# A change to a kernel

A Trainium2 kernel in raw Bass. Each change is traced through the code before it is run; then its result is given, and at the end why.

## The inputs

The reference program's inputs, by name, type and shape:

~~~text
L0_attn_a_x: float32 [8, 1024, 256]
L0_attn_a_Wqkv: float32 [256, 768]
L0_attn_a_bqkv: float32 [768]
L0_attn_a_Wout: float32 [256, 256]
L0_attn_a_bout: float32 [256]
L0_attn_a_Wgate: float32 [256, 256]
L0_attn_a_bgate: float32 [256]
L0_attn_a_pos_bias: float32 [40, 16]
L0_attn_b_W1: float32 [256, 768]
L0_attn_b_b1: float32 [768]
L0_attn_b_W2: float32 [256, 256]
L0_attn_b_b2: float32 [256]
L0_ffn_gate_w: float32 [32, 256]
L0_ffn_gate_b: float32 [32]
L0_ffn_w1: float32 [32, 257, 1024]
L0_ffn_w2: float32 [32, 1025, 256]
~~~

## The kernel

This version passes the check below. Parts that the changes do not touch are left out, as marked.

~~~python
from contextlib import ExitStack
import concourse.bass as bass
from concourse import mybir
P = 128
F32 = mybir.dt.float32
BF16 = mybir.dt.bfloat16
ALU = mybir.AluOpType
ACT = mybir.ActivationFunctionType
AX = mybir.AxisListType
B, N, D = 8, 1024, 256
NT = N // P
KD = D // P
H, HD = 16, 16
G, HG = 4, 4
PARTS = 3
PART_PAIRS = ((0, 0), (1, 1), (2, 0), (0, 1), (1, 0), (0, 2))
QK_ROWS = len(PART_PAIRS) * HD
ALL_ROWS = QK_ROWS + PARTS
NE, HE, TOPK = 32, 1024, 8
EPS = 1e-5
NEG = -1e30
LOWEST = -3e38
# ... lines 23 to 35 left out
    first, second = count(1), count(2)
# ... lines 37 to 46 left out
def layer_norm_stats(dve, act_sem, dve_sem, stats, mv, std, rstd):
    done = 0
    for t in range(B * NT):
        dve.bn_aggr(mv[:, t, :], stats[:, t, :]).then_inc(dve_sem, 1)
    done += B * NT
    dve.wait_ge(dve_sem, done)
    dve.tensor_scalar(std[:, :], mv[:, :, 1], EPS, None, ALU.add).then_inc(dve_sem, 1)
    done += 1
    dve.wait_ge(act_sem, 1)
    dve.reciprocal(rstd[:, :], std[:, :]).then_inc(dve_sem, 1)
    return done
STATS_STEPS = B * NT + 1
# ... lines 59 to 99 left out
        for n, step in enumerate(steps):
# ... lines 101 to 105 left out
    first = [("z", 0, 0), ("zt", 0, 0), ("z", 0, 1), ("zt", 0, 1)] + projection("q", 0, 0) + projection("k", 0, 0)
# ... lines 107 to 110 left out
    seq = []
# ... lines 112 to 137 left out
    for step in seq:
        out.append(step)
        if step[0] in "qk":
            out += waiting
            waiting = division(*step)
        elif waiting and (step[0] in ("S", "mx", "v", "zt", "ot") or step[0] == "PV" and step[4] in (3, 7)):
# ... lines 144 to 151 left out
def band_attention(nc, x, x_sb, stats, ident, w, scratch):
    BY_TOKEN, BY_RESIDUE = 4, 3
    seq = band_schedule()
# ... lines 155 to 159 left out
        for step in seq:
            if step[0] in kinds:
                total[name] = nth[name, step] = total.get(name, 0) + 1
    for step in seq:
# ... lines 164 to 170 left out
    def before(b, g, back=1):
        n = b * G + g - back
        return divmod(n, G) if n >= 0 else None
    with ExitStack() as ctx:
        sb = lambda name, shape, dt=F32: ctx.enter_context(nc.sbuf_tensor("a_" + name, shape, dt))
        sem = lambda name: ctx.enter_context(nc.semaphore("a_" + name))
        wqk = sb("wqk", [P, 2, KD, H, HD])
        wv = sb("wv", [P, KD, D])
        wout = sb("wout", [P, KD, D])
        wgate = sb("wgate", [P, KD, D])
        bqk = sb("bqk", [P, 2, 2])
        row_home = sb("row_home", [AT_ROWS + HG * PARTS, 2, N], BF16)
        bias_rows = row_home[0:PARTS, 0, 0:3 * D].rearrange("a (n d) -> a n d", n=3)
        ones_rows = row_home[0:PARTS, 1, 0:P]
        neg_rows = row_home[AT_ROWS:AT_ROWS + HG * PARTS, :, :]
        ident16 = sb("ident16", [P, P], BF16)
# ... lines 187 to 191 left out
        mv = sb("mv", [P, B * NT, 2])
        rstd = sb("rstd", [P, B * NT])
        std = sb("std", [P, B * NT])
        V_BIAS, GATE_BIAS, OUT_BIAS = range(3)
# ... lines 196 to 218 left out
        outT_ps = ctx.enter_context(nc.psum_tensor("a_outT_ps", [P, N], F32))
        x_loaded = [sem(f"x_loaded{n}") for n in range(B // 2)]
        norm_steps, std_ready, bias_in = sem("norm_steps"), sem("std_ready"), sem("bias_in")
# ... lines 222 to 226 left out
        with ExitStack() as setup:
            ssb = lambda name, shape, dt=F32: setup.enter_context(nc.sbuf_tensor("a_" + name, shape, dt))
            ssem = lambda name: setup.enter_context(nc.semaphore("a_" + name))
# ... lines 230 to 232 left out
            row = ssb("row", [1, 3, D])
            row_parts = ssb("row_parts", [1, PARTS, 3, D], BF16)
            picked = ssb("picked", [P, 8, 2])
            weights_in, rows_in, ident_made, line_steps, lines_moved, row_steps = (
                ssem(n) for n in ("weights_in", "rows_in", "ident_made", "line_steps", "lines_moved", "row_steps"))
            n_loads = 2 * KD + 4 + 3
            n_lines = 4 + 1 + len(NEAR) + 2 * len(FAR)
            with nc.Block() as block:
                @block.sync
                def _(sp):
                    def quarter(n):
                        sp.dma_start(x_sb[:, 2 * n * NT:2 * (n + 1) * NT, :],
                                     x[2 * n:2 * n + 2].rearrange("b (i p) d -> p (b i) d", p=P)).then_inc(x_loaded[n], 16)
                    quarter(0)
                    with nc.allow_non_contiguous_dma(reason="heads' weights and biases, loaded once"):
                        for m in range(2):
                            for kd in range(KD):
                                sp.dma_start(wqk[:, m, kd, :, :], w["qkv"][kd * P:(kd + 1) * P, m * D:(m + 1) * D].rearrange(
                                    "p (h d) -> p h d", d=HD)).then_inc(weights_in, 16)
                            for half in range(2):
                                lo = m * D + half * P
                                sp.dma_start(bqk[:, m, half:half + 1], w["bqkv"][lo:lo + P].rearrange("(p a) -> p a", a=1)
                                             ).then_inc(weights_in, 16)
                    sp.dma_start(wv[:, :, :], w["qkv"][:, 2 * D:3 * D].rearrange("(k p) n -> p k n", p=P)).then_inc(weights_in, 16)
                    sp.dma_start(wout[:, :, :], w["out"].rearrange("(k p) n -> p k n", p=P)).then_inc(weights_in, 16)
                    sp.dma_start(wgate[:, :, :], w["gate"].rearrange("(k p) n -> p k n", p=P)).then_inc(weights_in, 16)
                    for n, line in enumerate((w["bqkv"][2 * D:3 * D], w["bgate"], w["bout"])):
                        sp.dma_start(row[:, n, :], line.rearrange("(a n) -> a n", a=1)).then_inc(rows_in, 16)
                    for n in range(1, B // 2):
                        quarter(n)
                    sp.wait_ge(row_steps, 6)
                    sp.dma_start(bias_rows[:, :, :], row_parts[0:1, :, :, :]).then_inc(rows_in, 16)
                    sp.wait_ge(weights_in, 16 * n_loads)
                    sp.wait_ge(rows_in, 64)
                @block.gpsimd
                def _(pool):
                    pool.memset(ident[:, :], 0.0).then_inc(ident_made, 1)
                    pool.memset(ident16[:, :], 0.0).then_inc(ident_made, 1)
                    pool.wait_ge(ident_made, 2)
                    for eye in (ident, ident16):
                        pool.affine_select(out=eye[:, :], in_=eye[:, :], compare_op=ALU.not_equal, fill=1.0, base=0,
                                           pattern=[[-1, P]], channel_multiplier=1).then_inc(ident_made, 1)
                    pool.memset(ones_rows[:, :], 1.0)
                    pool.memset(v_near[:, :, :, :], 0.0)
                    pool.memset(v_far[:, :, :], 0.0)
                    pool.memset(v_stage[:, :, :, :], 1.0).then_inc(ident_made, 1)
                    pool.wait_ge(ident_made, 5)
                    for stack in k_near + k_far:
                        pool.memset(stack[QK_ROWS:ALL_ROWS, :, :], 1.0)
                @block.scalar
                def _(act):
                    with nc.allow_non_contiguous_dma(reason="640 biases, transposed"):
                        act.dma_start(pos[:, :], w["pos_bias"].rearrange("o h -> h o")).then_inc(lines_moved, 16)
                    act.wait_ge(line_steps, n_lines)
                    for kind, (rows, line) in enumerate(((BLK, LINE_N), (RES, LINE_F))):
                        for lines, name in ((line_k, "line_k"), (line_q, "line_q")):
                            act.dma_start(scratch[f"{name}{kind}"].ap(), lines[kind][:, :].unsqueeze(1).to_broadcast([H, rows, line])
                                          ).then_inc(lines_moved, 16)
                    act.wait_ge(lines_moved, 80)
                    for kind, (rows, line) in enumerate(((BLK, LINE_N), (RES, LINE_F))):
                        for tile, name in ((bias_k[:, :, kind, :], "line_k"), (bias_q[kind][:, :, :], "line_q")):
                            windows = bass.AP(scratch[f"{name}{kind}"].ap().tensor, rows - 1, [[line - 1, rows], [rows * line, H], [1, 64]])
                            for lo in range(0, P, rows):
                                act.dma_start(tile[lo:lo + rows, :, :], windows).then_inc(bias_in, 16)
                    act.wait_ge(norm_steps, 2 * NT + 1)
                    act.activation(std[:, 0:2 * NT], std[:, 0:2 * NT], ACT.Sqrt).then_inc(std_ready, 1)
# ... lines 299 to 349 left out
        filled, taken_dve, taken_act = (sem(n) for n in ("filled", "taken_dve", "taken_act"))
# ... lines 351 to 366 left out
        with nc.Block() as block:
# ... lines 368 to 447 left out
            def _(pe):
# ... lines 449 to 459 left out
                def products(dst, rows, h, left, right, ahead, start):
                    for blk in range(N // BLK):
                        i, c = divmod(blk, 4)
                        lo = BLK * blk - (0 if ahead else BLK)
                        first, last = max(lo, 0), min(lo + 64, N)
# ... lines 465 to 473 left out
                def quarter(dst, kind, b, part, n):
# ... lines 475 to 479 left out
                    weights, bias = {"v": (wv, V_BIAS), "gate": (wgate, GATE_BIAS), "op": (wout, OUT_BIAS)}[kind]
                    to = dst[:, n * D:(n + 1) * D]
                    for kd in range(KD):
                        tokens = flatT[:, (n * KD + kd) * P:(n * KD + kd + 1) * P] if kind == "op" else \
# ... lines 484 to 780 left out
DEPTH = 3
# ... lines 782 to 785 left out
def dense_schedule():
    def projections(b, half):
        out = []
        for which in "qk":
            out += [(which, b, half)] + [(step, b, half, which) for step in ("part0", "rest1", "part1", "part2", "spill")]
        return out
    def tokens(b):
        return [step for i4 in range(2) for step in (("z", b, i4), ("zt", b, i4))]
    def values(b):
        return [("v", b, i4) for i4 in range(2)]
    def beat_units(kind, b, g):
        return [(kind, b, g, u, h) for u in range(UNITS) for h in range(HG if u < 4 else HG // 2)]
    def maxima(b, g):
        out = [[] for _ in range(BEATS)]
        units = beat_units("mx", b, g)
        for n, step in enumerate(units):
            out[n * (BEATS - 5) // len(units)].append(step)
        out[BEATS - 5].append(("mred", b, g))
        out[BEATS - 3] += [("mt", b, g), ("mrow", b, g)]
        return out
# ... lines 806 to 816 left out
    def others(b, g):
        out = [[] for _ in range(BEATS)]
        def put(steps, first, every=1):
# ... lines 820 to 823 left out
        elif b:
            put(outputs(b - 1), 4)
            put([("stats", b - 1, i4) for i4 in range(2)], 14)
        if b < B - 1:
            if g == 0:
                put(tokens(b + 1), 10)
            if g in (1, 3):
                put(projections(b + 1, g // 2), 5)
# ... lines 832 to 840 stand in the diff
            ahead, after = divmod(b * G + g + 2, G), divmod(b * G + g + 1, G)
            beside = others(b, g)
            tops = maxima(*after) if after[0] < B else [[]] * BEATS
            if ahead[0] < B:
                seq.append(("stack",) + ahead)
            for n, step in enumerate(beat_units("S", b, g)):
# ... lines 847 to 850 left out
                for _ in range((h > 0) if u < 4 else 1 + h):
                    if left:
                        seq.append(left.pop(0))
                        if seq[-1][3] == UNITS - 1:
                            seq.append(("ote",) + seq[-1][1:3])
                seq += tops[n] + beside[n]
# ... lines 857 to 862 stand in the diff
    BY_ACT = ("S", "zt", "v", "at")
    nth, total = {}, {}
    for name, kinds in {"filled": BY_DVE + BY_ACT, "taken_dve": BY_DVE, "taken_act": BY_ACT, "qk": ("q", "k"), **{kind: (kind,) for kind in (
            "S", "PV", "ote", "z", "mred", "part0", "rest1", "part1", "part2", "mrow")}}.items():
        for step in seq:
            if step[0] in kinds:
                total[name] = nth[name, step] = total.get(name, 0) + 1
    for step in seq:
# ... lines 871 to 876 left out
    def before(b, g, back=1):
# ... lines 878 to 881 left out
    last_pieces = {}
# ... lines 883 to 960 stand in the diff
        parts = [sb(f"parts{m}", [P, PARTS, N], BF16) for m in range(2)]
        q_stack = [sb(f"q_stack{n}", [ALL_ROWS, HG, N], BF16) for n in range(DEPTH)]
        k_stack = [sb(f"k_stack{n}", [ALL_ROWS, HG, N], BF16) for n in range(DEPTH)]
        v1 = [sb(f"v1_{n}", [P, NT, H, HD + 1]) for n in range(2)]
        probs = [sb(f"probs{n}", [P, N]) for n in range(2 * HG)]
        tops = sb("tops", [P, HG, 4 * NT + NT // 2])
        neg_off = sb("neg_off", [P, HG, NT])
        neg_max = sb("neg_max", [P, HG, NT])
        neg_parts = sb("neg_parts", [P, PARTS, HG, NT], BF16)
        neg_rows = sb("neg_rows", [PARTS * HG * NT, P], BF16)
        outT = sb("outT", [P, N])
        recip = sb("recip", [P, NT, HG])
        flat = sb("flat", [P, NT, D])
# ... lines 974 to 980 stand in the diff
            sem(n) for n in ("part0_done", "rest1_done", "part1_done", "part2_done", "mrows_in"))
# ... lines 982 to 988 stand in the diff
        def probs_of(b, g, u, h):
            return probs[HG * (((b * G + g) * UNITS + u) % 2) + h]
        def stack_of(b, g):
            return (b * G + g) % DEPTH
        with nc.Block() as block:
            @block.sync
            def _(sp):
                for step in seq:
                    kind = step[0]
                    if kind == "spill":
# ... lines 999 to 1001 left out
                        if b:
                            for g in (2 * half, 2 * half + 1):
                                n = stack_of(b - 1, g)
                                sp.wait_ge(stacked[n], STACK * count(f"stack{n}", "stack", b - 1, g))
                        for part in range(PARTS):
                            sp.dma_start(scratch["parts"].ap()[m, half, :, part], parts[m][:, part, :]).then_inc(spilled[m], 16)
                    elif kind == "stack":
# ... lines 1009 to 1014 left out
                        for m, stack in enumerate((q_stack, k_stack)):
                            for row0, part, parts_n in runs(m):
                                src = scratch["parts"].ap()[m, g // 2, g % 2 * HG:(g % 2 + 1) * HG, part:part + parts_n]
                                sp.dma_start(stack[n][row0 * HD:(row0 + parts_n) * HD, :, :],
                                             src.rearrange("h a d n -> (a d) h n")).then_inc(stacked[n], 16)
                    elif kind == "mrow":
                        _, b, g = step
                        sp.wait_ge(taken_dve, count("taken_dve", "mt", b, g))
                        sp.dma_start(q_stack[stack_of(b, g)][QK_ROWS:ALL_ROWS, :, :], neg_rows[:, :]).then_inc(mrows_in, 16)
# ... lines 1024 to 1030 stand in the diff
                        pool.wait_ge(taken_act, count("taken_act", *step))
                        blocks = probs_of(b, g, u, h)[:, :].rearrange("p (j q) -> p j q", q=P)
                        pool.affine_select(out=blocks, in_=blocks, compare_op=ALU.is_ge, fill=0.0, base=0,
                                           pattern=[[0, NT], [1, P]], channel_multiplier=-1).then_inc(masked, 1)
                    elif step[0] == "rest1":
                        _, b, half, which = step
                        pool.wait_ge(part0_done, count("part0", "part0", b, half, which))
                        pool.tensor_tensor(full[:, :], full[:, :], parts["qk".index(which)][:, 0, :], ALU.subtract).then_inc(rest1_done, 1)
                    elif step[0] == "part2":
                        _, b, half, which = step
                        m = "qk".index(which)
                        pool.wait_ge(part1_done, count("part1", "part1", b, half, which))
# ... lines 1043 to 1049 stand in the diff
                        by = users[n]
                        if by[0] in BY_DVE:
                            pe.wait_ge(taken_dve, nth["taken_dve", by])
                        else:
                            pe.wait_ge(taken_act, nth["taken_act", by])
# ... lines 1055 to 1060 stand in the diff
                        if u == 0 and h == 0:
                            if kind == "S":
                                pe.wait_ge(mrows_in, 16 * count("mrow", "mrow", b, g))
                            else:
                                pe.wait_ge(stacked[n], STACK * count(f"stack{n}", "stack", b, g))
# ... lines 1066 to 1085 left out
                    elif kind == "PV":
# ... lines 1087 to 1090 left out
                        else:
                            pe.wait_ge(taken_act, count("taken_act", "S", b, g, u, HG - 1 if u < 4 else HG // 2 - 1))
                        if begins:
                            if prev := before(b, g):
                                pe.wait_ge(ote_done, count("ote", "ote", *prev))
                            pe.wait_ge(taken_act, count("taken_act", "v", b, 1))
                        for j, at in [(4 * n + i, 512 * n + P * i) for i in range(4)] if u == 0 else [unit_tiles(u)[n]]:
                            first, last = (at, at + P) if u == 0 else (lo, hi)
                            at -= P * j if u == 0 else P * (j + 1)
                            for h in range(HG):
                                src, base = (probs_of(b, g, u, h), at) if u < 4 else (probs_of(b, g, u, h // 2), at + 512 * (h % 2))
# ... lines 1102 to 1134 left out
                    elif kind == "mt":
# ... lines 1136 to 1138 left out
                        pe.transpose(dst[:, :].bitcast(BF16)[0:PARTS * HG * NT, 0:P], neg_parts[:, :, :, :].rearrange("p a h i -> p (a h i)"),
                                     ident16[:, :]).then_inc(filled, 1)
# ... lines 1141 to 1147 left out
                    elif kind == "at":
                        _, b, i4 = step
                        pe.wait_ge(taken_dve, count("taken_dve", "ot", b, G - 1))
# ... lines 1151 to 1156 left out
                    elif kind == "op":
                        _, b, i4 = step
                        pe.wait_ge(taken_act, count("taken_act", "at", b, i4))
                        dst = slot_free(step)
                        for i in range(4):
                            for kd in range(KD):
                                pe.matmul(dst[:, i * D:(i + 1) * D], flatT[:, (i * KD + kd) * P:(i * KD + kd + 1) * P], wout[:, kd, :],
                                          start=kd == 0, stop=False)
                            ins = pe.matmul(dst[:, i * D:(i + 1) * D], ones_rows[:, :], bias_rows[:, OUT_BIAS, :], start=False, stop=True)
# ... lines 1166 to 1176 stand in the diff
                        _, b, i4 = step
                        if i4 or b:
                            dve.wait_ge(filled, count("filled", "zt", b - 1 + i4, 1 - i4))
                        for i in range(4):
# ... lines 1181 to 1188 stand in the diff
                        for u in range(1, UNITS):
                            for tile, at in unit_maxima(u):
                                first = NT * u + at // P
                                ins = dve.tensor_reduce(neg_off[:, :, tile], tops[:, :, first:first + tile], AX.X, ALU.max, negate=True)
# ... lines 1193 to 1195 left out
                        dve.scalar_tensor_tensor(out=neg_max[:, :, :], in0=tops[:, :, 0:NT], scalar=-1.0, in1=neg_off[:, :, :],
                                                 op0=ALU.mult, op1=ALU.min).then_inc(mred_chain, 1)
# ... lines 1198 to 1201 left out
                        dve.tensor_tensor(neg_max[:, :, :], neg_max[:, :, :], neg_parts[:, 0, :, :], ALU.subtract).then_inc(mred_chain, 1)
# ... lines 1203 to 1205 left out
                        dve.tensor_tensor(neg_parts[:, 2, :, :], neg_max[:, :, :], neg_parts[:, 1, :, :], ALU.subtract).then_inc(mred_done, 1)
                    elif kind == "stats":
                        _, b, i4 = step
                        dve.wait_ge(taken_dve, count("taken_dve", "op", b, i4))
                        for t in range(b * NT + 4 * i4, b * NT + 4 * i4 + 4):
                            dve.bn_stats(stats[:, t, :], x_sb[:, t, :])
                    elif kind in BY_DVE:
# ... lines 1213 to 1219 left out
                            src = src[:, :].rearrange("p (c k) -> p c k", k=P) if u < 4 else src[:, :].rearrange("p (h c k) -> p h c k", h=2, k=P)
                            ins = dve.tensor_reduce(out, src, AX.X, ALU.max)
                        elif kind in ("q", "k"):
# ... lines 1223 to 1228 stand in the diff
                            if prev := before(b, g):
                                dve.wait_ge(mrows_in, 16 * count("mrow", "mrow", *prev))
                            ins = dve.tensor_copy(neg_rows[:, :], src[:, :].bitcast(BF16)[0:PARTS * HG * NT, 0:P])
                        elif kind == "ot":
                            _, b, g = step
                            o = src[:, :].rearrange("p (i h d) -> p i h d", i=NT, h=HG)
                            dve.reciprocal(recip[:, :, :], o[:, :, :, HD]).then_inc(recip_done, 1)
                            dve.wait_ge(recip_done, b * G + g + 1)
                            ins = dve.tensor_tensor(flat[:, :, g * HG * HD:(g + 1) * HG * HD].rearrange("p i (h d) -> p i h d", d=HD),
                                                    o[:, :, :, 0:HD], recip[:, :, :].unsqueeze(3).to_broadcast([P, NT, HG, HD]), ALU.mult)
                        elif kind == "op":
                            _, b, i4 = step
                            xt = x_sb[:, b * NT + 4 * i4:b * NT + 4 * i4 + 4, :].rearrange("p i d -> p (i d)")
                            ins = dve.tensor_tensor(xt, src[:, :], xt, ALU.add)
# ... lines 1243 to 1249 stand in the diff
                        _, b, g, u, h = step
# ... lines 1251 to 1254 left out
                        act.activation(probs_of(b, g, u, h)[:, :], slot_of(step)[:, :], ACT.Exp).then_inc(taken_act, 1)
                    elif kind == "ote":
# ... lines 1257 to 1260 left out
                        act.activation(outT[:, :], outT_ps[:, :], ACT.Copy).then_inc(ote_done, 1)
                    elif kind == "part0":
                        _, b, half, which = step
                        m = "qk".index(which)
                        act.wait_ge(taken_dve, count("taken_dve", which, b, half))
# ... lines 1266 to 1273 left out
                    elif kind in ("zt", "v", "at"):
# ... lines 1275 to 1277 left out
                        if kind == "zt":
# ... lines 1279 to 1284 stand in the diff
                                act.wait_ge(filled, count("filled", "op", b - 1 + i4, 1 - i4))
                            ins = act.activation(flatT[:, :], src, ACT.Copy)
# ... lines 1287 to 1293 stand in the diff
        mv = sb("mv", [P, B * NT, 2])
        rstd = sb("rstd", [P, B * NT])
# ... lines 1296 to 1304 left out
        w1_in = [sem(f"w1_in{n}") for n in range(SLOTS)]
        w2_in = [sem(f"w2_in{n}") for n in range(SLOTS)]
# ... lines 1307 to 1315 left out
        with ExitStack() as setup:
            ssb = lambda name, shape: setup.enter_context(nc.sbuf_tensor(tag + name, shape, F32))
            std = ssb("std", [P, B * NT])
            b1 = ssb("b1", [NE, HE])
            gw = ssb("gw", [NE, D])
            small_in, stat_steps, std_ready, turned = (
                setup.enter_context(nc.semaphore(tag + n)) for n in ("small_in", "stat_steps", "std_ready", "turned"))
            with nc.Block() as block:
                @block.sync
                def _(sp):
                    sp.dma_start(b1[:, :], w["w1"][:, D, :]).then_inc(small_in, 16)
                    sp.dma_start(gw[:, :], w["gate_w"]).then_inc(small_in, 16)
                    for q in range(4):
                        sp.dma_start(b2[32 * q:32 * q + NE, :], w["w2"][:, HE, :]).then_inc(small_in, 16)
                        with nc.allow_non_contiguous_dma(reason="32 biases"):
                            sp.dma_start(gate_b[32 * q:32 * q + NE, :], w["gate_b"].rearrange("(e a) -> e a", a=1)).then_inc(small_in, 16)
                    for n in range(SLOTS):
                        load_w1(sp, n, n)
                        load_w2(sp, n, n)
                @block.scalar
                def _(act):
                    act.wait_ge(stat_steps, STATS_STEPS)
                    act.activation(std[:, :], std[:, :], ACT.Sqrt).then_inc(std_ready, 1)
                @block.tensor
                def _(pe):
                    pe.wait_ge(small_in, 160)
                    for c in range(HE // P):
                        pe.transpose(bank[0][:, c * NE:(c + 1) * NE], b1[:, c:HE:HE // P], ident[0:NE, 0:NE])
                    for kd in range(KD):
                        ins = pe.transpose(bank[1][:, kd * NE:(kd + 1) * NE], gw[:, kd * P:(kd + 1) * P], ident[0:NE, 0:NE])
                    ins.then_inc(turned, 1)
                @block.vector
                def _(dve):
                    layer_norm_stats(dve, std_ready, stat_steps, stats, mv, std, rstd)
                    dve.wait_ge(turned, 1)
                    dve.tensor_copy(b1T[:, :, :].rearrange("p c e -> p (c e)"), bank[0][:, 0:HE // P * NE])
                    dve.tensor_copy(gate_wT[:, :, :].rearrange("p k e -> p (k e)"), bank[1][:, 0:KD * NE])
        with ExitStack() as choose:
            ssb = lambda name, shape: choose.enter_context(nc.sbuf_tensor(tag + name, shape, F32))
            ssem = lambda name: choose.enter_context(nc.semaphore(tag + name))
# ... lines 1356 to 1361 left out
            z_ready_act = ssem("z_ready_act")
            z_ready, z_turned, zT_ready, logits_done, logits_ready = (
                ssem(n) for n in ("z_ready", "z_turned", "zT_ready", "logits_done", "logits_ready"))
            top_steps, exp_ready, w_ready, w_turned, wtok_ready = (
                ssem(n) for n in ("top_steps", "exp_ready", "w_ready", "w_turned", "wtok_ready"))
            merge_done, merged_ready, merged_turned = (ssem(n) for n in ("merge_done", "merged_ready", "merged_turned"))
            CH = B * NT // 4
# ... lines 1369 to 1375 stand in the diff
                        gq, i = divmod(c, NT)
# ... lines 1377 to 1461 left out
                def _(dve):
# ... lines 1463 to 1475 left out
                    def top_mark(gq):
                        if gq:
                            dve.wait_ge(top_steps, 5 * gq)
                        dve.match_replace(marked[:, :], top[:, gq, :], logits[:, gq, :], LOWEST).then_inc(top_steps, 1)
                    def top_weights(gq):
# ... lines 1481 to 1483 left out
                        dve.scalar_tensor_tensor(out=wT[:, gq, :], in0=marked[:, :], scalar=LOWEST, in1=wT[:, gq, :],
                                                 op0=ALU.is_equal, op1=ALU.mult).then_inc(top_steps, 1)
                        dve.wait_ge(top_steps, 5 * gq + 5)
                        dve.tensor_scalar(wT[:, gq, :], wT[:, gq, :], inv[:, gq, :], None, ALU.mult).then_inc(w_ready, 1)
# ... lines 1488 to 1503 left out
                    for n in range(0, B * NT, 2):
# ... lines 1505 to 1511 left out
                        if n == 12:
# ... lines 1513 to 1518 stand in the diff
                    dve.wait_ge(merged_turned, 1)
# ... lines 1520 to 1524 left out
        with ExitStack() as run:
            rsb = lambda name, shape: run.enter_context(nc.sbuf_tensor(tag + name, shape, F32))
            rsem = lambda name: run.enter_context(nc.semaphore(tag + name))
# ... lines 1528 to 1531 left out
            cleared, lhs1_ready, hid_done, hid_ready, hid_turned, pre_ready, hidT_ready, out_done, out_ready, moved = (
                rsem(n) for n in ("cleared", "lhs1_ready", "hid_done", "hid_ready", "hid_turned", "pre_ready",
# ... lines 1534 to 1586 left out
                def _(pool):
                    for n in range(2):
                        pool.memset(lhs1[n][:, :, :, :], 0.0).then_inc(cleared, 1)
                        pool.memset(hidT[n][:, :, :, :], 0.0).then_inc(cleared, 1)
                    pool.wait_ge(cleared, 4)
                    def emit(it, last=False):
                        for half in range(2):
                            wait(pool, hid_done, it, lambda i: 4 * (2 * i + half - 1) if 2 * i + half >= 2 else None)
                            pool.tensor_copy(lhs1[half][:, :, :, 0:B],
                                             mergedT[:, :, bass.ds(it * 8 + 4 * half, 4), :]).then_inc(lhs1_ready, 1)
                    pairs(pool, emit)
                    for u in range(UNITS_OUT):
                        for q in range(2, 4):
                            pool.wait_ge(taken, 2 * u + q - 1)
                            xt = two_tiles(u, q)
                            pool.tensor_tensor(xt, spare[:, q - 2, :], xt, ALU.add).then_inc(added, 1)
# ... lines 1603 to 1729 left out
def build(nc, a, out):
    scratch = {f"{name}{kind}": nc.dram_tensor(f"{name}{kind}_dram", [H, rows, line], dt)
               for kind, (rows, line) in enumerate(((BLK, LINE_N), (RES, LINE_F))) for name, dt in (("line_k", F32), ("line_q", BF16))}
    scratch["values"] = nc.dram_tensor("values_dram", [2, N, H * (HD + 1)], F32)
    scratch["parts_near"] = nc.dram_tensor("parts_near_dram", [2, 2, 2, 8, PARTS, HD, N], BF16)
    scratch["parts"] = nc.dram_tensor("parts_dram", [2, 2, 8, PARTS, HD, N], BF16)
    attn_a = {"qkv": a["L0_attn_a_Wqkv"], "bqkv": a["L0_attn_a_bqkv"], "out": a["L0_attn_a_Wout"], "bout": a["L0_attn_a_bout"],
              "gate": a["L0_attn_a_Wgate"], "bgate": a["L0_attn_a_bgate"], "pos_bias": a["L0_attn_a_pos_bias"]}
    attn_b = {"qkv": a["L0_attn_b_W1"], "bqkv": a["L0_attn_b_b1"], "out": a["L0_attn_b_W2"], "bout": a["L0_attn_b_b2"]}
    experts = {"gate_w": a["L0_ffn_gate_w"], "gate_b": a["L0_ffn_gate_b"], "w1": a["L0_ffn_w1"], "w2": a["L0_ffn_w2"]}
    scratch["outputs"] = nc.dram_tensor("outputs_dram", [B, NE, D], F32)
# ... lines 1741 to 1748 stand in the diff
        "L0_ffn_gate_w", "L0_ffn_gate_b", "L0_ffn_w1", "L0_ffn_w2"]
# ... lines 1750 to 1764 left out
~~~

## The check

Each version is built for the chip and then run in the instruction-level simulator with its race detector on. The run must end, and the outputs must be finite and agree with the reference within bounds. A version can fail by a data race, a semaphore race, a deadlock, NaN or inf, wrong values, a read of memory that it has not written, or a refusal by the build. The simulator fills memory that was never written with NaN and refuses most reads of bytes that still belong to an earlier tile.

## Change 1, to the kernel above

~~~diff
--- before.py
+++ after.py
@@ -832,9 +832,9 @@
             if g == 2:
                 put(values(b + 1), 6, 3)
         return out
-    seq = tokens(0) + projections(0, 0) + [("stack", 0, 0)] + projections(0, 1) + [("stack", 0, 1)] + values(0)
-    for steps in maxima(0, 0):
-        seq += steps
+    seq = tokens(0) + projections(0, 0) + [("stack", 0, 0)] + values(0)
+    first, second = [step for steps in maxima(0, 0) for step in steps], projections(0, 1)
+    seq += first[:6] + second[:6] + first[6:12] + second[6:] + [("stack", 0, 1)] + first[12:]
     left = []
     for b in range(B):
         for g in range(G):
@@ -857,6 +857,11 @@
             left += pieces(b, g, UNITS - 1)
     seq += left + [("ote", B - 1, G - 1)]
     return seq + outputs(B - 1) + [("stats", B - 1, i4) for i4 in range(2)]
+def dense_constants(nc, ctx):
+    sb = lambda name, shape, dt=F32: ctx.enter_context(nc.sbuf_tensor("b_" + name, shape, dt))
+    return {"wqk": sb("wqk", [P, 2, KD, H, HD]), "wv": sb("wv", [P, KD, H, HD]), "wout": sb("wout", [P, KD, D]), "bqk": sb("bqk", [P, 2, 2]),
+            "bias_rows": sb("bias_rows", [PARTS, 2, D], BF16), "ones_rows": sb("ones_rows", [PARTS, P], BF16),
+            "ident16": sb("ident16", [P, P], BF16), "later": sb("later", [P, P], BF16)}
 def dense_attention(nc, x_sb, stats, ident, w, scratch):
     seq = dense_schedule()
     BY_DVE = ("mx", "q", "k", "ot", "op", "mt")
@@ -883,78 +888,16 @@
     for step in seq:
         if step[0] == "PV":
             last_pieces[step[1:4]] = step
-    wq_cols = lambda m, kd: w["qkv"][kd * P:(kd + 1) * P, :].rearrange("p (h m d) -> p h m d", m=3, d=HD)[:, :, m, :]
-    bias_of = lambda m: w["bqkv"].rearrange("(h m d) -> h m d", m=3, d=HD)[:, m, :]
     with ExitStack() as ctx:
         sb = lambda name, shape, dt=F32: ctx.enter_context(nc.sbuf_tensor("b_" + name, shape, dt))
         sem = lambda name: ctx.enter_context(nc.semaphore("b_" + name))
-        wqk = sb("wqk", [P, 2, KD, H, HD])
-        wv = sb("wv", [P, KD, H, HD])
-        wout = sb("wout", [P, KD, D])
-        bqk = sb("bqk", [P, 2, 2])
-        bias_rows = sb("bias_rows", [PARTS, 2, D], BF16)
-        ones_rows = sb("ones_rows", [PARTS, P], BF16)
-        ident16 = sb("ident16", [P, P], BF16)
-        later = sb("later", [P, P], BF16)
         mv = sb("mv", [P, B * NT, 2])
         rstd = sb("rstd", [P, B * NT])
+        std = sb("std", [P, B * NT])
         V_BIAS, OUT_BIAS = range(2)
-        with ExitStack() as setup:
-            ssb = lambda name, shape, dt=F32: setup.enter_context(nc.sbuf_tensor("b_" + name, shape, dt))
-            ssem = lambda name: setup.enter_context(nc.semaphore("b_" + name))
-            std = ssb("std", [P, B * NT])
-            row = ssb("row", [1, 2, D])
-            row_parts = ssb("row_parts", [1, PARTS, 2, D], BF16)
-            weights_in, rows_in, stat_steps, std_ready, pool_steps, row_steps = (
-                ssem(n) for n in ("weights_in", "rows_in", "stat_steps", "std_ready", "pool_steps", "row_steps"))
-            n_loads = 3 * KD + 2 * 2 + 1
-            with nc.Block() as block:
-                @block.sync
-                def _(sp):
-                    with nc.allow_non_contiguous_dma(reason="heads' weights and biases, loaded once"):
-                        for m in range(2):
-                            for kd in range(KD):
-                                sp.dma_start(wqk[:, m, kd, :, :], wq_cols(m, kd)).then_inc(weights_in, 16)
-                            for half in range(2):
-                                sp.dma_start(bqk[:, m, half:half + 1], bias_of(m)[8 * half:8 * half + 8, :]).then_inc(weights_in, 16)
-                        for kd in range(KD):
-                            sp.dma_start(wv[:, kd, :, :], wq_cols(2, kd)).then_inc(weights_in, 16)
-                        sp.dma_start(wout[:, :, :], w["out"].rearrange("(k p) n -> p k n", p=P)).then_inc(weights_in, 16)
-                        sp.dma_start(row[:, V_BIAS, :].rearrange("a (h d) -> a h d", d=HD), bias_of(2).rearrange("(a h) d -> a h d", a=1)
-                                     ).then_inc(rows_in, 16)
-                    sp.dma_start(row[:, OUT_BIAS, :], w["bout"].rearrange("(a n) -> a n", a=1)).then_inc(rows_in, 16)
-                    sp.wait_ge(row_steps, 5)
-                    sp.dma_start(bias_rows[:, :, :], row_parts[0:1, :, :, :]).then_inc(rows_in, 16)
-                    sp.wait_ge(weights_in, 16 * n_loads)
-                    sp.wait_ge(rows_in, 48)
-                @block.gpsimd
-                def _(pool):
-                    pool.memset(ones_rows[:, :], 1.0)
-                    pool.memset(ident16[:, :], 0.0).then_inc(pool_steps, 1)
-                    pool.memset(later[:, :], 0.0).then_inc(pool_steps, 1)
-                    pool.wait_ge(pool_steps, 2)
-                    pool.affine_select(out=ident16[:, :], in_=ident16[:, :], compare_op=ALU.not_equal, fill=1.0, base=0,
-                                       pattern=[[-1, P]], channel_multiplier=1).then_inc(pool_steps, 1)
-                    pool.affine_select(out=later[:, :], in_=later[:, :], compare_op=ALU.is_ge, fill=NEG, base=0,
-                                       pattern=[[-1, P]], channel_multiplier=1).then_inc(pool_steps, 1)
-                    pool.wait_ge(pool_steps, 4)
-                @block.scalar
-                def _(act):
-                    act.wait_ge(stat_steps, STATS_STEPS)
-                    act.activation(std[:, :], std[:, :], ACT.Sqrt).then_inc(std_ready, 1)
-                @block.vector
-                def _(dve):
-                    layer_norm_stats(dve, std_ready, stat_steps, stats, mv, std, rstd)
-                    dve.wait_ge(rows_in, 32)
-                    for part in range(PARTS):
-                        dve.tensor_copy(row_parts[:, part, :, :], row[:, :, :]).then_inc(row_steps, 1)
-                        if part < PARTS - 1:
-                            dve.wait_ge(row_steps, 2 * part + 1)
-                            dve.tensor_tensor(row[:, :, :], row[:, :, :], row_parts[:, part, :, :], ALU.subtract).then_inc(row_steps, 1)
-                            dve.wait_ge(row_steps, 2 * part + 2)
-                    dve.wait_ge(weights_in, 16 * n_loads)
-                    dve.tensor_scalar(bqk[:, 0, :], bqk[:, 0, :], HD ** -0.5, None, ALU.mult).then_inc(stat_steps, 1)
-                    dve.tensor_scalar(wqk[:, 0, :, :, :], wqk[:, 0, :, :, :], HD ** -0.5, None, ALU.mult).then_inc(stat_steps, 1)
+        wqk, wv, wout, bqk, bias_rows, ones_rows, ident16, later = (
+            w[name] for name in ("wqk", "wv", "wout", "bqk", "bias_rows", "ones_rows", "ident16", "later"))
+        stat_steps, std_ready = sem("stat_steps"), sem("std_ready")
         zb = sb("zb", [P, 4, D])
         zT = sb("zT", [P, KD, N])
         full = sb("full", [P, N])
@@ -974,7 +917,7 @@
         flatT = sb("flatT", [P, N])
         slots = [ctx.enter_context(nc.psum_tensor(f"b_slot{n}", [P, N], F32)) for n in range(SLOTS_PS)]
         outT_ps = ctx.enter_context(nc.psum_tensor("b_outT_ps", [P, N], F32))
-        cleared, filled, taken_dve, taken_act = (sem(n) for n in ("cleared", "filled", "taken_dve", "taken_act"))
+        cleared, v_cleared, filled, taken_dve, taken_act = (sem(n) for n in ("cleared", "v_cleared", "filled", "taken_dve", "taken_act"))
         masked, pv_done, ote_done, z_ready, mred_chain, mred_done, recip_done = (
             sem(n) for n in ("masked", "pv_done", "ote_done", "z_ready", "mred_chain", "mred_done", "recip_done"))
         part0_done, rest1_done, part1_done, part2_done, mrows_in = (
@@ -982,7 +925,7 @@
         spilled = [sem(f"spilled{n}") for n in range(2)]
         stacked = [sem(f"stacked{n}") for n in range(DEPTH)]
         SPILL, STACK = 16 * PARTS, 16 * sum(len(runs(which)) for which in range(2))
-        N_CLEARED = DEPTH + 2 + 2
+        N_CLEARED = DEPTH + 2
         MRED = 5
         def slot_of(step):
             return slots[(nth["filled", step] - 1) % SLOTS_PS]
@@ -1024,7 +967,7 @@
             @block.gpsimd
             def _(pool):
                 for n in range(2):
-                    pool.memset(v1[n][:, :, :, :], 1.0).then_inc(cleared, 1)
+                    pool.memset(v1[n][:, :, :, :], 1.0).then_inc(v_cleared, 1)
                 for step in seq:
                     if step[0] == "S" and step[3] == 0:
                         _, b, g, u, h = step
@@ -1043,7 +986,6 @@
                         pool.tensor_tensor(parts[m][:, 2, :], full[:, :], parts[m][:, 1, :], ALU.subtract).then_inc(part2_done, 1)
             @block.tensor
             def _(pe):
-                pe.wait_ge(cleared, N_CLEARED)
                 def slot_free(step):
                     n = nth["filled", step] - 1 - SLOTS_PS
                     if n >= 0:
@@ -1055,6 +997,8 @@
                     return slot_of(step)
                 for step in seq:
                     kind = step[0]
+                    if step[:3] == ("mx", 0, 0) and step[3:] == (0, 0):
+                        pe.wait_ge(cleared, N_CLEARED)
                     if kind in ("S", "mx"):
                         _, b, g, u, h = step
                         n = stack_of(b, g)
@@ -1166,11 +1110,8 @@
                         ins.then_inc(filled, 1)
             @block.vector
             def _(dve):
-                for n in range(DEPTH):
-                    dve.memset(k_stack[n][QK_ROWS:ALL_ROWS, :, :], 1.0).then_inc(cleared, 1)
-                dve.memset(outT_ps[:, :], 0.0).then_inc(cleared, 1)
-                dve.memset(neg_off[:, :, :], -LOWEST).then_inc(cleared, 1)
-                dve.wait_ge(cleared, N_CLEARED)
+                layer_norm_stats(dve, std_ready, stat_steps, stats, mv, std, rstd)
+                dve.wait_ge(stat_steps, STATS_STEPS + 1)
                 for step in seq:
                     kind = step[0]
                     if kind == "z":
@@ -1181,8 +1122,14 @@
                             t = b * NT + 4 * i4 + i
                             ins = dve.tensor_scalar(zb[:, i, :], x_sb[:, t, :], mv[:, t, 0:1], rstd[:, t:t + 1], ALU.subtract, ALU.mult)
                         ins.then_inc(z_ready, 1)
+                        if (b, i4) == (0, 1):
+                            dve.memset(k_stack[0][QK_ROWS:ALL_ROWS, :, :], 1.0).then_inc(cleared, 1)
+                            dve.memset(outT_ps[:, :], 0.0).then_inc(cleared, 1)
+                            dve.memset(neg_off[:, :, :], -LOWEST).then_inc(cleared, 1)
                     elif kind == "mred":
                         _, b, g = step
+                        if (b, g) == (0, 0):
+                            dve.wait_ge(cleared, N_CLEARED)
                         dve.wait_ge(taken_dve, count("taken_dve", "mx", b, g, UNITS - 1, HG // 2 - 1))
                         if prev := before(b, g):
                             dve.wait_ge(filled, count("filled", "mt", *prev))
@@ -1223,6 +1170,9 @@
                             _, b, half = step
                             m = "qk".index(kind)
                             hold(dve, part2_done, count("qk", *step) - 1)
+                            if (kind, b, half) == ("q", 0, 1):
+                                for stack in k_stack[1:]:
+                                    dve.memset(stack[QK_ROWS:ALL_ROWS, :, :], 1.0).then_inc(cleared, 1)
                             ins = dve.tensor_scalar(full[:, :], src[:, :], bqk[:, m, half:half + 1], None, ALU.add)
                         elif kind == "mt":
                             _, b, g = step
@@ -1243,7 +1193,8 @@
                         ins.then_inc(taken_dve, 1)
             @block.scalar
             def _(act):
-                act.wait_ge(cleared, N_CLEARED)
+                act.wait_ge(stat_steps, STATS_STEPS)
+                act.activation(std[:, :], std[:, :], ACT.Sqrt).then_inc(std_ready, 1)
                 for step in seq:
                     kind = step[0]
                     if kind == "S":
@@ -1279,6 +1230,8 @@
                             ins = act.activation(zT[:, :, i4 * 4 * P:(i4 + 1) * 4 * P].rearrange("p k (i q) -> p i k q", q=P),
                                                  src.rearrange("p (i k q) -> p i k q", i=4, k=KD), ACT.Copy)
                         elif kind == "v":
+                            if not b:
+                                act.wait_ge(v_cleared, 2)
                             ins = act.activation(v1[b % 2][:, 4 * i4:4 * i4 + 4, :, 0:HD], src.rearrange("p (i h d) -> p i h d", i=4, d=HD), ACT.Copy)
                         else:
                             if i4 or b:
@@ -1287,7 +1240,7 @@
                         ins.then_inc(taken_act, 1)
 SLOTS = 4
 QUADS = NE // 4
-def ffn(nc, x_sb, stats, ident, w, scratch, tag, out=None):
+def ffn(nc, x_sb, stats, ident, w, scratch, tag, out=None, beside=None):
     with ExitStack() as ctx:
         sb = lambda name, shape, dt=F32: ctx.enter_context(nc.sbuf_tensor(tag + name, shape, dt))
         sem = lambda name: ctx.enter_context(nc.semaphore(tag + name))
@@ -1369,7 +1322,53 @@
             def tile_at(n):
                 c, q = divmod(n, 4)
                 return (4 * (c // NT) + q) * NT + c % NT
+            if beside:
+                row = choose.enter_context(nc.sbuf_tensor(tag + "row", [1, 2, D], F32))
+                row_parts = choose.enter_context(nc.sbuf_tensor(tag + "row_parts", [1, PARTS, 2, D], BF16))
+                weights_in, rows_in, row_steps = (ssem(n) for n in ("weights_in", "rows_in", "row_steps"))
+                dense, wd = beside
+                n_loads = 3 * KD + 2 * 2 + 1
+                wq_cols = lambda m, kd: wd["qkv"][kd * P:(kd + 1) * P, :].rearrange("p (h m d) -> p h m d", m=3, d=HD)[:, :, m, :]
+                bias_of = lambda m: wd["bqkv"].rearrange("(h m d) -> h m d", m=3, d=HD)[:, m, :]
             with nc.Block() as block:
+                @block.sync
+                def _(sp):
+                    if beside:
+                        with nc.allow_non_contiguous_dma(reason="heads' weights and biases, loaded once"):
+                            sp.dma_start(row[:, 0, :].rearrange("a (h d) -> a h d", d=HD), bias_of(2).rearrange("(a h) d -> a h d", a=1)
+                                         ).then_inc(rows_in, 16)
+                            sp.dma_start(row[:, 1, :], wd["bout"].rearrange("(a n) -> a n", a=1)).then_inc(rows_in, 16)
+                            for m in range(2):
+                                for kd in range(KD):
+                                    sp.dma_start(dense["wqk"][:, m, kd, :, :], wq_cols(m, kd)).then_inc(weights_in, 16)
+                                for half in range(2):
+                                    sp.dma_start(dense["bqk"][:, m, half:half + 1], bias_of(m)[8 * half:8 * half + 8, :]).then_inc(weights_in, 16)
+                            for kd in range(KD):
+                                sp.dma_start(dense["wv"][:, kd, :, :], wq_cols(2, kd)).then_inc(weights_in, 16)
+                            sp.dma_start(dense["wout"][:, :, :], wd["out"].rearrange("(k p) n -> p k n", p=P)).then_inc(weights_in, 16)
+                        sp.wait_ge(row_steps, 9)
+                        sp.dma_start(dense["bias_rows"][:, :, :], row_parts[0:1, :, :, :]).then_inc(rows_in, 16)
+                        sp.wait_ge(rows_in, 48)
+                @block.gpsimd
+                def _(pool):
+                    if beside:
+                        eye, later = dense["ident16"], dense["later"]
+                        pool.memset(eye[:, :], 0.0).then_inc(row_steps, 1)
+                        pool.memset(later[:, :], 0.0).then_inc(row_steps, 1)
+                        pool.wait_ge(row_steps, 2)
+                        pool.affine_select(out=eye[:, :], in_=eye[:, :], compare_op=ALU.not_equal, fill=1.0, base=0,
+                                           pattern=[[-1, P]], channel_multiplier=1).then_inc(row_steps, 1)
+                        pool.affine_select(out=later[:, :], in_=later[:, :], compare_op=ALU.is_ge, fill=NEG, base=0,
+                                           pattern=[[-1, P]], channel_multiplier=1).then_inc(row_steps, 1)
+                        pool.wait_ge(row_steps, 4)
+                        pool.memset(dense["ones_rows"][:, :], 1.0)
+                        pool.wait_ge(rows_in, 32)
+                        for part in range(PARTS):
+                            pool.tensor_copy(row_parts[:, part, :, :], row[:, :, :]).then_inc(row_steps, 1)
+                            if part < PARTS - 1:
+                                pool.wait_ge(row_steps, 2 * part + 5)
+                                pool.tensor_tensor(row[:, :, :], row[:, :, :], row_parts[:, part, :, :], ALU.subtract).then_inc(row_steps, 1)
+                                pool.wait_ge(row_steps, 2 * part + 6)
                 @block.tensor
                 def _(pe):
                     def logit(c):
@@ -1513,6 +1512,10 @@
                             top_mark(1)
                         if n == 18:
                             top_weights(1)
+                    if beside:
+                        dve.wait_ge(weights_in, 16 * n_loads)
+                        dve.tensor_scalar(dense["bqk"][:, 0, :], dense["bqk"][:, 0, :], HD ** -0.5, None, ALU.mult)
+                        dve.tensor_scalar(dense["wqk"][:, 0, :, :, :], dense["wqk"][:, 0, :, :, :], HD ** -0.5, None, ALU.mult)
                     dve.wait_ge(merge_done, B * NT)
                     for gq in range(2):
                         dve.tensor_copy(merged[:, gq, :], bank[gq][:, 0:D]).then_inc(merged_ready, 1)
@@ -1741,8 +1744,10 @@
     with (nc.sbuf_tensor("x_sb", [P, B * NT, D], F32) as x_sb, nc.sbuf_tensor("ident", [P, P], F32) as ident,
           nc.sbuf_tensor("stats", [P, B * NT, 6], F32) as stats):
         band_attention(nc, a["L0_attn_a_x"], x_sb, stats, ident, attn_a, scratch)
-        ffn(nc, x_sb, stats, ident, experts, scratch, "f1_")
-        dense_attention(nc, x_sb, stats, ident, attn_b, scratch)
+        with ExitStack() as dense:
+            constants = dense_constants(nc, dense)
+            ffn(nc, x_sb, stats, ident, experts, scratch, "f1_", beside=(constants, attn_b))
+            dense_attention(nc, x_sb, stats, ident, constants, scratch)
         ffn(nc, x_sb, stats, ident, experts, scratch, "f2_", out)
 _INS = ["L0_attn_a_x", "L0_attn_a_Wqkv", "L0_attn_a_bqkv", "L0_attn_a_Wout", "L0_attn_a_bout", "L0_attn_a_Wgate",
         "L0_attn_a_bgate", "L0_attn_a_pos_bias", "L0_attn_b_W1", "L0_attn_b_b1", "L0_attn_b_W2", "L0_attn_b_b2",
~~~

### Trace

1. The hunks, in order.
- `dense_schedule`: the prologue becomes `first[:6] + second[:6] + first[6:12] + second[6:] + [("stack", 0, 1)] + first[12:]`.
- `dense_constants`: `wqk`, `wv`, `wout`, `bqk`, `bias_rows`, `ones_rows`, `ident16` and `later` become tiles made outside.
- `dense_attention`: the setup block goes; `std`, `stat_steps`, `std_ready` move to the main scope; a semaphore `v_cleared` is added; `N_CLEARED` goes from `DEPTH + 2 + 2` to `DEPTH + 2`.
- Pool: the `v1` memsets increment `v_cleared`.
- PE: the wait on `cleared` moves from the top to the first `mx` step.
- DVE: the statistics move to its top; three memsets follow the second `z`, two more sit in the first `q` of half 1; a wait stands at the first `mred`.
- ACT: the Sqrt moves to the top; a wait on `v_cleared` is put before the copies into `v1` for b = 0.
- `ffn`: parameter `beside`, tiles `row` and `row_parts`, sync and Pool programs, DVE scaling.
- `build`: `constants` spans the first `ffn` and the dense attention.

2. Schedule. `maxima(0, 0)` puts the `mx` units in order into beats up to `BEATS - 5`, and only then `mred`, `mt`, `mrow`. With HG = 4, u = 0 gives four units and u = 1 gives four more, so `first[:6]` is `mx` (0,0), (0,1), (0,2), (0,3), (1,0), (1,1) as (u, h). `projections(0, 1)` has 12 steps, six per matrix, so `second[:6]` is `("q", 0, 1)`, its four part steps and a spill. Thus six `mx` steps precede `("q", 0, 1)` in the order every engine walks.

3. Constants. Does every tile get a writer before its first dense read? DMA fills `wqk` (4), `bqk` (4), `wv` (2) and `wout` (1), 11 loads. `n_loads` = 3*2 + 4 + 1 = 11, and DVE waits for 176 before scaling. `ident16`, `later` and `ones_rows` are written by Pool, `bias_rows` by the third row DMA, with `sp.wait_ge(rows_in, 48)`. All have writers under the names that `w[name]` looks up.

4. `row_steps` counts: memsets give 2, wait 2; selects give 4, wait 4; copy 5, wait 5; subtract 6, wait 6; copy 7, wait 7; subtract 8, wait 8; copy 9. Sync waits for 9. Pool's waits separate its dependent instructions, and `rows_in` reaches 32 only with both row loads landed, because the third is issued after 9. The count agrees. Pool touches SBUF only here, as it must, since GpSimd has no PSUM access.

5. Statistics. 64 `bn_aggr` give 64, the wait is 64, the add gives 65, ACT waits for `STATS_STEPS` = 65 and does the Sqrt, DVE waits `std_ready` 1, and the reciprocal gives 66. `dve.wait_ge(stat_steps, STATS_STEPS + 1)` asks for 66, so `rstd` is complete before `z` reads it. No fault.

6. Space in the dense part, in bytes per partition. Outer tiles: 65536 + 512 + 1536 = 67584. Constants: 4096 + 2048 + 2048 + 16 + 1024 + 3*256 = 10000. `mv`, `rstd`, `std`: 1024. `zb`, `zT`, `full`: 16384. `parts`: 12288. Stacks: 49152. `v1`: 17408. `probs`: 32768. `tops` to `neg_rows`: 576 + 128 + 128 + 192 + 256 = 1280. `outT`, `recip`, `flat`, `flatT`: 16512. The sum is 224400, which is 4976 below 229376. The Trainium skill's SBUF page gives about 208 KiB usable after the descriptor scratch, but the version that passes already holds 224144, so that reserve cannot be binding here; the growth is the 256 bytes of `std`. The sum for `ffn` cannot be formed from the printed lines; its growth is the 10000 bytes of constants, plus 5120 in `choose`.

7. `v1`. Two memsets raise `v_cleared` to 2, and ACT's first write has `act.wait_ge(v_cleared, 2)` in front. Pool issues them before any step, so they depend on nothing. PE's PV reads wait on `taken_act` for `v`, and the ones column is therefore set too.

8. Who raises `cleared`? After `z` (0, 1): `k_stack[0]`, `outT_ps`, `neg_off`, giving 3. At `("q", 0, 1)`: `for stack in k_stack[1:]`, two more, giving 5. The old total of 7 was exactly three stacks, `outT_ps`, `neg_off` and two `v1` memsets, so no unseen increment is part of the count. `N_CLEARED` = 3 + 2 = 5.

9. Who waits for 5? DVE at `mred` (0, 0), after `q` (0, 1) in its own order: satisfiable by itself. PE, however, does `pe.wait_ge(cleared, N_CLEARED)` at `step[:3] == ("mx", 0, 0) and step[3:] == (0, 0)`, which is `first[0]`. At that moment DVE has passed the second `z` and the half-0 `q`, so `cleared` is 3. Can DVE get to the other two memsets while PE waits?

10. DVE's next steps in `seq` are the six `mx` steps, since `BY_DVE` begins with "mx". Each reduces `src`, the PSUM slot that PE fills for that very step. The wait in front lies in left-out lines 1213 to 1219, but the products must be waited for: PE counts `filled` for each BY_DVE and BY_ACT step, and without a wait the reduction would read the slot against PE's write. So DVE stops at `mx` (0, 0, 0, 0) until PE has computed it.

11. Could the `mx` steps be skirted? Even past them, the memsets sit inside the `q` branch of the same BY_DVE arm, in front of the `tensor_scalar` that reads `src` for `("q", 0, 1)`. PE computes that product after its six `mx` steps, all behind the same wait. DVE is a strict FIFO and its program order is that of `seq`, so nothing moves the memsets forward.

12. The cycle is closed: PE at `mx` (0,0,0,0) needs `cleared` 5; the fourth and fifth increments need DVE to finish six `mx` steps; those need PE's products. ACT and Pool raise no `cleared`. It holds on every schedule, with 3 against 5.

13. Weighing. The constants, the statistics and `v1` are closed by their counts. Space in `ffn` stays open without evidence against it. The certain fault is PE's wait for all `DEPTH` stacks before the first `mx`, while two of those stacks are cleared after six `mx` steps on DVE. The run should stop in the dense attention's prologue, with PE and DVE waiting on each other.

Verdict before the run: it deadlocks (chance of passing: 3 in 100).

### Result

The version deadlocked.

~~~text
DeadlockException: Deadlock detected!
simulate(): machine quiescent with 23 timeline(s) still parked — deadlock:
  core 0 I-31960: parked on SemWait { wait: SyncWait { sync_type: semaphore, id: 205, ant_name: Some("b_part2_done"), wait_mode: sem_ge_imm, wait_value: Some(3), wait_reg: None }, receive_overhead_ns: 0 }
  core 0 I-32520: parked on SemWait { wait: SyncWait { sync_type: semaphore, id: 202, ant_name: Some("b_part0_done"), wait_mode: sem_ge_imm, wait_value: Some(3), wait_reg: None }, receive_overhead_ns: 35 }
  core 0 I-32956: parked on SemWait { wait: SyncWait { sync_type: semaphore, id: 190, ant_name: Some("b_cleared"), wait_mode: sem_ge_imm, wait_value: Some(5), wait_reg: None }, receive_overhead_ns: 12 }
[cut]
~~~

## Trying a fix

Trace step 12 holds: the line parked on `b_cleared` with `wait_value: Some(5)` is PE's wait before the first `mx`, where DVE has supplied 3. A repair can ask only for those three there and the full `N_CLEARED` before `k_stack[1]` is read; the message is cut.

~~~diff
--- before.py
+++ after.py
@@ -998,6 +998,6 @@
                 for step in seq:
                     kind = step[0]
-                    if step[:3] == ("mx", 0, 0) and step[3:] == (0, 0):
-                        pe.wait_ge(cleared, N_CLEARED)
+                    if step in (("mx", 0, 0, 0, 0), ("mx", 0, 1, 0, 0)):
+                        pe.wait_ge(cleared, N_CLEARED if step[2] else N_CLEARED - (DEPTH - 1))
                     if kind in ("S", "mx"):
                         _, b, g, u, h = step
~~~

The first wait becomes 3, which DVE reaches after `z` (0, 1). PE can then feed the six `mx` steps and `("q", 0, 1)`, so counts 4 and 5 follow, ordered after that wait. The wait for 5 precedes group (0, 1) and needs only earlier DVE work. No space is added. The remaining risk is a left-out reader of another stack, or a race that the deadlock hid in the moved statistics or the dense loop; a pass is the likelier outcome. Chance of passing: 88 in 100.

The patched version passed the check.

The pass confirms that waiting for three memsets before the first `mx`, and for all five before `mx` of (0, 1), breaks the cycle; the patched version was not run on a chip. It cures the fault and leaves the memsets where the change put them. It gives up one wait for two, tied to the order of the increments. Moving the `k_stack[1:]` loop ahead of the first `mx` on DVE is another place to mend. No hunk was tested alone.

## Why change 1 failed

The rule comes from the code: each engine walks `seq` in order, so a wait can be met only if the increments that it counts do not depend on work behind it. Before the change all the clears stood ahead of the step loops: DVE's and Pool's memsets needed no product of PE, so PE's wait for the full count at its top could always be met.

A chip would hang too (not run): the Trainium skill's page on hangs lists unsatisfiable semaphore waits, and its PSUM page makes the VectorE queue strict FIFO.

The trace in hindsight. The right cause was reached, and steps 9 to 12 decided it. Step 10 leaned on left-out lines for DVE's wait on `filled`, and step 8 inferred from the old total of 7 that no increment is hidden. The parked wait supports the first, and the pass of the patched version supports both. The doubt about space in `ffn` is settled, since the kernel was built and simulated.

To carry over. When set-up memsets are spread into a step list while another engine waits for their full count, check that the last increment counted precedes, in its own engine's order, every step that needs, directly or through another engine, work that the waiting engine does after that wait. Steps that need only its work before the wait may come first.
